# Group-normalised eight-head self-attention with 1x1 shortcut convolution and residual add

A Trainium2 kernel in raw Bass, and a series of changes to it. Each change is traced through the code, then its result is given.

For each of four batch items the kernel normalises x over groups of 16 channels, forms Q, K, V and a shortcut from fp16 high and low parts, and adds the shortcut and the gamma-weighted attention to x. Attention runs in four blocks of two heads; each block walks 6 query chunks of 384 columns and 18 key tiles, with TensorE filling `SL` with scores, ScalarE writing exponentials into the three slots of `PE32`, and VectorE and Pool writing their residuals into `PLO`. `weigh` accumulates the products with `V` in `OB`, `evacuate` copies them to `Oe`, and `weigh_by` on Pool normalises them into `attn`, which `finish` transposes and adds to the output. While one block runs, TensorE and VectorE compute the score maxima that shift the next block's softmax. Every engine traces the same `program` with its own counters in `At`, and semaphores whose thresholds come from those counters order the engines.

## The inputs

The reference program's inputs, by name, type and shape:

~~~text
x: float32 [4, 512, 48, 48]
L0_conv_Wq: float32 [512, 512]
L0_conv_Wk: float32 [512, 512]
L0_conv_Wv: float32 [512, 512]
L0_conv_Wsc: float32 [512, 512]
L0_conv_gamma: float32 [1, 512, 1, 1]
~~~

## The kernel

This version passes the check below.

~~~python
from contextlib import ExitStack
import concourse.bass as bass
from concourse import mybir
F32 = mybir.dt.float32
F16 = mybir.dt.float16
BF16 = mybir.dt.bfloat16
ALU = mybir.AluOpType
ACT = mybir.ActivationFunctionType
AX = mybir.AxisListType
P = 128
BATCH, C, N = 4, 512, 48 * 48
HEADS = 8
D = C // HEADS
CT = C // P
BLOCKS = HEADS // 2
CH = 384
NCH = N // CH
QT = CH // P
MT = N // P
V1 = 2 * D + 1
OW = V1 + 1
PB = 3
PAIR = 2 * CH
PARTS = N // PAIR
GROUP = C // 32
EPS = 1e-5
WS = 64.0
QS = 8.0
ONE = 256.0
SS = QS * QS
UNITS = NCH * MT
U_W, U_GN, U_SC, U_V, U_QK, U_SHIFT, U_FIN = 4 * CT, 2, CT * 3, MT, NCH, 1, 3
def build(nc, x, wq, wk, wv, wsc, gamma, out):
    ctx = ExitStack()
    with ctx:
        def sb(name, shape, dt):
            return ctx.enter_context(nc.sbuf_tensor(name, shape, dt))
        def sem(name):
            return ctx.enter_context(nc.semaphore(name))
        QH = sb("QH", [P, 2, 2, N], F16)
        KH = sb("KH", [P, 2, 2, N], F16)
        QB = sb("QB", [P, 2, 2, N], F16)
        KB = sb("KB", [P, 2, 2, N], F16)
        V = sb("V", [P, MT, HEADS * V1], F16)
        xh = sb("xh", [P, CT, N], F16)
        xl = sb("xl", [P, CT, N], F16)
        WT = sb("WT", [P, 4, 2, CT, C], F16)
        PE32 = sb("PE32", [P, PB, PAIR], F32)
        PLO = sb("PLO", [P, PB, PAIR], F16)
        xr = sb("xr", [P, N], F32)
        attn = sb("attn", [P, N], F32)
        Oe = sb("Oe", [P, 2, QT, V1], F32)
        gam = sb("gam", [P, C], F32)
        identf = sb("identf", [P, P], F32)
        identh = sb("identh", [P, P], F16)
        gmat = sb("gmat", [P, P], F32)
        mx3 = sb("mx3", [P, 2, MT * PARTS], F32)
        cmx = sb("cmx", [P, 2 * MT], F32)
        cneg = sb("cneg", [P, 2 * MT], F32)
        c16 = sb("c16", [P, 4 * MT], F16)
        cT = sb("cT", [4 * MT, P], F16)
        rc = sb("rc", [P, 2, QT, 1], F32)
        stat = sb("stat", [P, CT, NCH, 6], F32)
        mv = sb("mv", [P, CT, 2], F32)
        gn = sb("gn", [P, 10, CT], F32)
        gn_mean, gn_dev, gn_sq, gn_var, gn_ve, gn_root, gn_r, gn_a, gn_b, gn_rstd = (
            gn[:, i, :] for i in range(10))
        SL = [ctx.enter_context(nc.psum_tensor(f"SL{i}", [P, 2, 512], F32)) for i in range(2)]
        MX = ctx.enter_context(nc.psum_tensor("MX", [P, 2, 512], F32))
        OB = ctx.enter_context(nc.psum_tensor("OB", [P, 2, 512], F32))
        stage = PE32[:, :, :].rearrange("p a n -> p (a n)")[:, 0:2 * PAIR].bitcast(F16).rearrange(
            "p (s a n) -> p s a n", s=2, a=4)
        wnat = [t[:, :, :].rearrange("p t n -> p (t n)").bitcast(F32) for t in (xh, xl)]
        xrc = xr[:, :].rearrange("p (s n) -> p s n", s=3)
        s_const = sem("s_const")
        s_wld = sem("s_wld")
        s_gam = sem("s_gam")
        s_d = sem("s_d")
        s_hi = sem("s_hi")
        s_dfree = sem("s_dfree")
        s_score = sem("s_score")
        s_exp = sem("s_exp")
        s_rest = sem("s_rest")
        s_restp = sem("s_restp")
        s_pfree = sem("s_pfree")
        s_mx = sem("s_mx")
        s_mxf = sem("s_mxf")
        s_oe = sem("s_oe")
        s_rc = sem("s_rc")
        s_pool = sem("s_pool")
        s_post = sem("s_post")
        s_cc = sem("s_cc")
        s_ct = sem("s_ct")
        s_crow = sem("s_crow")
        s_pack = [sem(f"s_pack{i}") for i in range(2)]
        s_qk = sem("s_qk")
        s_gx = [sem(f"s_gx{i}") for i in range(2)]
        s_gd = sem("s_gd")
        s_gt = sem("s_gt")
        s_gh = sem("s_gh")
        s_gv = sem("s_gv")
        s_mark = sem("s_mark")
        s_phase = sem("s_phase")
        s_gn0 = sem("s_gn0")
        s_gn = sem("s_gn")
        s_gs = sem("s_gs")
        s_ld = [sem(f"s_ld{i}") for i in range(3)]
        s_add = sem("s_add")
        s_st = [sem(f"s_st{i}") for i in range(3)]
        block = ctx.enter_context(nc.Block())
        class At:
            def __init__(self):
                self.d = self.hi = self.blk = self.gn = self.ring = self.qk = self.mxblk = 0
            def goto_body(self, b):
                self.d = self.d + b * (U_GN + U_SC + U_V + BLOCKS * (U_QK + U_SHIFT + U_FIN))
                self.hi = self.hi + b * (U_V + BLOCKS * U_QK)
                self.blk = self.blk + b * BLOCKS
                self.gn = self.gn + b
                self.ring = self.ring + b * (BLOCKS + 4)
                self.qk = self.qk + b * BLOCKS
                self.mxblk = self.mxblk + b * BLOCKS
                return self
        def program(eng, do):
            at = At()
            do.weights(at)
            do.norm(at, 0)
            do.shortcut(at, 0)
            do.values(at)
            do.qk(at, 0)
            do.maxima(at)
            do.shift(at, 0)
            do.qk(at, 1)
            def body(b, at, last):
                for j in range(BLOCKS):
                    following = not last or j + 1 < BLOCKS
                    do.attend(at, b, j, following)
                    if following:
                        do.shift(at, (j + 1) % 2)
                    do.finish(at, b, j)
                    if j == BLOCKS - 2 and not last:
                        do.norm(at, b + 1)
                        do.shortcut(at, b + 1)
                    if j == BLOCKS - 1 and not last:
                        do.values(at)
                    if not last or j + 2 < BLOCKS:
                        do.qk(at, (j + 2) % BLOCKS)
            def placed(b):
                a = At()
                a.__dict__.update(at.__dict__)
                return a.goto_body(b)
            with eng.Fori(0, BATCH - 1) as b:
                body(b, placed(b), False)
            body(BATCH - 1, placed(BATCH - 1), True)
        def attend_chunks(eng, chunk):
            chunk(0, True)
            with eng.Fori(1, NCH) as c:
                chunk(c, False)
        def exps_before(at):
            return at.blk * UNITS
        @block.sync
        def _(sp):
            class Do:
                def weights(self, at):
                    for i, w in enumerate((wq, wk, wv, wsc)):
                        dst = wnat[i // 2][:, (i % 2) * CT * C:(i % 2 + 1) * CT * C]
                        sp.dma_start(dst.rearrange("p (t c) -> p t c", t=CT),
                                     w.rearrange("(t p) c -> p t c", p=P)).then_inc(s_wld, 16)
                    sp.dma_start(gam[:, :], gamma.partition_broadcast(P)).then_inc(s_gam, 16)
                def norm(self, at, b):
                    sp.wait_ge(s_d, at.d)
                    for s in range(3):
                        sp.wait_ge(s_st[s], 16 * at.ring)
                    for n in range(2 * CT):
                        if n >= 2:
                            sp.wait_ge(s_gd, 2 * CT * at.gn + n - 1)
                        sp.dma_start((xr, attn)[n % 2][:, :],
                                     x[bass.ds(b * C + (n % CT) * P, P), :]).then_inc(s_gx[n % 2], 16)
                    at.gn += 1
                    at.d += U_GN
                def piece(self, at, n):
                    sp.wait_ge(s_st[n % 3], 16 * (at.ring + n // 3))
                def shortcut(self, at, b):
                    def load(n):
                        self.piece(at, n)
                        sp.dma_start(xrc[:, n % 3, :], x[bass.ds(b * C + (n // 3) * P, P),
                                     (n % 3) * PAIR:(n % 3 + 1) * PAIR]).then_inc(s_ld[n % 3], 16)
                    sp.wait_ge(s_gd, 2 * CT * at.gn)
                    for n in range(3):
                        load(n)
                    for n in range(U_SC):
                        sp.wait_ge(s_add, 3 * at.ring + n + 1)
                        sp.dma_start(out[bass.ds(b * C + (n // 3) * P, P),
                                     (n % 3) * PAIR:(n % 3 + 1) * PAIR], xrc[:, n % 3, :]
                                     ).then_inc(s_st[n % 3], 16)
                        if n + 3 < U_SC:
                            load(n + 3)
                    at.ring += CT
                    at.d += U_SC
                def values(self, at):
                    at.d += U_V
                    at.hi += U_V
                def qk(self, at, j):
                    par = j % 2
                    with sp.Fori(0, NCH // 2) as a:
                        for u in range(2):
                            q0 = a * PAIR + u * CH
                            sp.wait_ge(s_qk, at.qk * NCH + a * 2 + u + 1)
                            for h in range(2):
                                hp = slice(h * D, (h + 1) * D)
                                for to, lane, part in ((QH, 0, 0), (QB, 0, 0), (KH, 0, 1), (KH, D, 1),
                                                       (QH, D, 2), (KB, 0, 3)):
                                    sp.dma_start(to[lane:lane + D, par, h, bass.ds(q0, CH)],
                                                 stage[hp, u, part, :]).then_inc(s_pack[u], 16)
                    at.qk += 1
                    at.d += U_QK
                    at.hi += U_QK
                def maxima(self, at):
                    at.mxblk += 1
                def shift(self, at, par):
                    sp.wait_ge(s_ct, at.mxblk)
                    for h in range(2):
                        for r in range(2):
                            row = (2 * r + h) * MT
                            sp.dma_start(QB[D + r:D + r + 1, par, h, :].rearrange("o (a n) -> o a n", n=P),
                                         cT[row:row + MT, :]).then_inc(s_crow, 16)
                    at.d += U_SHIFT
                def attend(self, at, b, j, following):
                    for n in range(3):
                        self.piece(at, n)
                        sp.dma_start(xrc[:, n, :], out[bass.ds(b * C + j * P, P), n * PAIR:(n + 1) * PAIR]
                                     ).then_inc(s_ld[n], 16)
                    at.blk += 1
                    at.mxblk += 1 if following else 0
                def finish(self, at, b, j):
                    for n in range(3):
                        sp.wait_ge(s_add, 3 * at.ring + n + 1)
                        sp.dma_start(out[bass.ds(b * C + j * P, P), n * PAIR:(n + 1) * PAIR],
                                     xrc[:, n, :]).then_inc(s_st[n], 16)
                    at.ring += 1
                    at.d += U_FIN
            program(sp, Do())
            for s in range(3):
                sp.wait_ge(s_st[s], 16 * BATCH * (CT + BLOCKS))
        @block.tensor
        def _(pe):
            def claim(at):
                pe.wait_ge(s_exp, exps_before(at))
                pe.wait_ge(s_dfree, at.d)
                pe.sem_inc(s_phase, 1)
            def three(dst, terms):
                n = 0
                for lhs, rhs in terms:
                    last = pe.matmul(dst, lhs, rhs, start=n == 0, stop=n == len(terms) - 1)
                    n += 1
                return last
            PARTS3 = [(0, 0), (0, 1), (1, 0)]
            xp = (xh, xl)
            class Do:
                def weights(self, at):
                    pe.wait_ge(s_const, 5)
                    pe.wait_ge(s_wld, 64)
                    for w in range(4):
                        wn = wnat[w // 2][:, (w % 2) * CT * C:(w % 2 + 1) * CT * C].rearrange(
                            "p (t c) -> p t c", t=CT)
                        for t in range(CT):
                            n = w * CT + t
                            if n >= 2:
                                pe.wait_ge(s_dfree, n - 1)
                            for o in range(CT):
                                last = pe.transpose(SL[n % 2][:, 0, o * P:(o + 1) * P],
                                                    wn[:, o, t * P:(t + 1) * P], identf[:, :])
                            last.then_inc(s_d, 1)
                    at.d += U_W
                    at.hi += U_W
                def norm(self, at, b):
                    claim(at)
                    pe.wait_ge(s_gv, 3 * at.gn + 1)
                    pe.matmul(SL[0][:, 0, 0:CT], gmat[:, :], mv[:, :, 0], start=True, stop=True).then_inc(s_d, 1)
                    pe.wait_ge(s_gv, 3 * at.gn + 2)
                    pe.matmul(SL[1][:, 0, 0:CT], gmat[:, :], gn_var, start=True, stop=True).then_inc(s_d, 1)
                    at.gn += 1
                    at.d += U_GN
                def shortcut(self, at, b):
                    pe.wait_ge(s_gd, 2 * CT * at.gn)
                    claim(at)
                    with pe.Fori(0, CT // 2) as a:
                        for n in range(6):
                            pe.wait_ge(s_dfree, at.d + a * 6 + n - 1)
                            for u in range(2):
                                q0 = (n % 3) * PAIR + u * CH
                                last = three(SL[n % 2][:, u, 0:CH], [
                                    (WT[:, 3, wp, t, bass.ds(a * 2 * P + (n // 3) * P, P)],
                                     xp[p][:, t, q0:q0 + CH]) for t in range(CT) for wp, p in PARTS3])
                            last.then_inc(s_d, 1)
                    at.ring += CT
                    at.d += U_SC
                def values(self, at):
                    claim(at)
                    with pe.Fori(0, MT // 2) as a:
                        for u in range(2):
                            pe.wait_ge(s_dfree, at.d + a * 2 + u - 1)
                            three(SL[u][:, 0, :], [
                                (xp[p][:, t, bass.ds(a * 2 * P + u * P, P)], WT[:, 2, wp, t, :])
                                for t in range(CT) for wp, p in PARTS3]).then_inc(s_d, 1)
                    at.d += U_V
                    at.hi += U_V
                def qk(self, at, j):
                    claim(at)
                    with pe.Fori(0, NCH // 2) as a:
                        for u in range(2):
                            pe.wait_ge(s_dfree, at.d + a * 2 + u - 1)
                            for w in range(2):
                                last = three(SL[u][:, w, 0:CH], [
                                    (WT[:, w, wp, t, j * P:(j + 1) * P],
                                     xp[p][:, t, bass.ds(a * PAIR + u * CH, CH)])
                                    for t in range(CT) for wp, p in PARTS3])
                            last.then_inc(s_d, 1)
                    at.qk += 1
                    at.d += U_QK
                    at.hi += U_QK
                def top(self, dst, par, c, k):
                    i, h, t = k // (2 * PARTS), k // PARTS % 2, k % PARTS
                    for u in range(2):
                        k0 = t * PAIR + u * CH
                        last = pe.matmul(dst[:, u, 0:CH], QH[:, par, h, bass.ds(c * CH + i * P, P)],
                                         KH[:, par, h, k0:k0 + CH], start=True, stop=True)
                    last.then_inc(s_mx, 1)
                def maxima(self, at):
                    for u in range(2):
                        pe.wait_ge(s_pack[u], 12 * 16 * (NCH // 2) * at.qk)
                    claim(at)
                    def chunk(c, first):
                        for k in range(MT):
                            if not (first and k < 3):
                                pe.wait_ge(s_mxf, c * MT + k - 2)
                            self.top((MX, SL[0], SL[1])[k % 3], 0, c, k)
                    attend_chunks(pe, chunk)
                    pe.wait_ge(s_mxf, UNITS)
                    at.mxblk += 1
                def shift(self, at, par):
                    claim(at)
                    pe.wait_ge(s_cc, 3 * at.mxblk)
                    pe.transpose(SL[0][0:4 * MT, 0, :].bitcast(F16)[:, 0:P], c16[:, :], identh[:, :]
                                 ).then_inc(s_d, 1)
                    at.d += U_SHIFT
                def attend(self, at, b, j, following):
                    par = j % 2
                    for u in range(2):
                        pe.wait_ge(s_pack[u], 12 * 16 * (NCH // 2) * at.qk)
                    pe.wait_ge(s_crow, 64 * at.mxblk)
                    claim(at)
                    def weigh(q, kk):
                        if kk % 3 < 2:
                            pe.wait_ge(s_rest, 12 * q + 2 * (kk // 3) + kk % 3 + 1)
                        else:
                            pe.wait_ge(s_restp, 12 * q + 2 * (kk // 3) + 2)
                        if kk == 0:
                            pe.wait_ge(s_oe, q)
                        for h in range(2):
                            v0 = (2 * j + h) * V1
                            for i in range(QT):
                                s0 = h * CH + i * P
                                acc = OB[:, h, i * OW:i * OW + V1]
                                upper = PE32[:, kk % PB, s0:s0 + P].bitcast(BF16)[:, 1:2 * P:2]
                                pe.matmul(acc, upper, V[:, kk, v0:v0 + V1], start=kk == 0 and i == 0,
                                          stop=False, skip_group_check=True)
                                last = pe.matmul(acc[:, D:V1], PLO[:, kk % PB, s0:s0 + P],
                                                 V[:, kk, v0 + D:v0 + V1], start=False,
                                                 stop=kk == MT - 1 and i == QT - 1, skip_group_check=True)
                        last.then_inc(s_pfree, 1)
                    def chunk(c, first):
                        q = at.blk * NCH + c
                        for k in range(MT):
                            if not (first and k < 2):
                                pe.wait_ge(s_exp, q * MT + k - 1)
                            for h in range(2):
                                pe.matmul(SL[k % 2][:, h, 0:CH], KH[:, par, h, k * P:(k + 1) * P],
                                          QH[:, par, h, bass.ds(c * CH, CH)], start=True, stop=False)
                                last = pe.matmul(SL[k % 2][:, h, 0:CH], KB[0:D + 2, par, h, k * P:(k + 1) * P],
                                                 QB[0:D + 2, par, h, bass.ds(c * CH, CH)],
                                                 start=False, stop=True)
                            last.then_inc(s_score, 1)
                            if following:
                                pe.wait_ge(s_mxf, (at.mxblk * NCH + c) * MT + k)
                                self.top(MX, 1 - par, c, k)
                            if k >= 2:
                                weigh(q, k - 2)
                            elif not first:
                                weigh(q - 1, MT + k - 2)
                    attend_chunks(pe, chunk)
                    for kk in (MT - 2, MT - 1):
                        weigh(at.blk * NCH + NCH - 1, kk)
                    at.blk += 1
                    at.mxblk += 1 if following else 0
                def finish(self, at, b, j):
                    claim(at)
                    pe.wait_ge(s_post, at.blk * NCH)
                    for n in range(U_FIN):
                        if n >= 2:
                            pe.wait_ge(s_dfree, at.d + n - 1)
                        for u in range(2):
                            for i in range(QT):
                                t = (n * 2 + u) * QT + i
                                last = pe.transpose(SL[n % 2][:, u, i * P:(i + 1) * P],
                                                    attn[:, t * P:(t + 1) * P], identf[:, :])
                        last.then_inc(s_d, 1)
                    at.ring += 1
                    at.d += U_FIN
            program(pe, Do())
        @block.scalar
        def _(act):
            class Do:
                def weights(self, at):
                    for n in range(U_W):
                        act.wait_ge(s_d, n + 1)
                        act.activation(WT[:, n // CT, 0, n % CT, :], SL[n % 2][:, 0, :], ACT.Copy,
                                       scale=WS).then_inc(s_hi, 1)
                    at.d += U_W
                    at.hi += U_W
                def norm(self, at, b):
                    act.wait_ge(s_gv, 3 * at.gn + 3)
                    act.activation(gn_root, gn_ve, ACT.Sqrt).then_inc(s_gs, 1)
                    for t in range(CT):
                        act.wait_ge(s_gt, CT * at.gn + t + 1)
                        act.activation(xh[:, t, :], (xr, attn)[t % 2][:, :], ACT.Copy).then_inc(s_gh, 1)
                    at.gn += 1
                    at.d += U_GN
                def shortcut(self, at, b):
                    at.ring += CT
                    at.d += U_SC
                def values(self, at):
                    with act.Fori(0, MT // 2) as a:
                        for u in range(2):
                            act.wait_ge(s_d, at.d + a * 2 + u + 1)
                            vv = V[:, bass.ds(a * 2 + u, 1), :].rearrange("p a (h x) -> p (a h) x", x=V1)
                            act.activation(vv[:, :, D:2 * D],
                                           SL[u][:, 0, :].rearrange("p (h d) -> p h d", d=D),
                                           ACT.Copy, scale=QS / WS).then_inc(s_hi, 1)
                    at.d += U_V
                    at.hi += U_V
                def qk(self, at, j):
                    act.wait_ge(s_pfree, exps_before(at))
                    with act.Fori(0, NCH // 2) as a:
                        for u in range(2):
                            act.wait_ge(s_d, at.d + a * 2 + u + 1)
                            act.wait_ge(s_pack[u], 12 * 16 * (NCH // 2 * at.qk + a))
                            act.activation(stage[:, u, 0:2, :], SL[u][:, :, 0:CH],
                                           ACT.Copy, scale=QS / WS).then_inc(s_hi, 1)
                    at.qk += 1
                    at.d += U_QK
                    at.hi += U_QK
                def maxima(self, at):
                    at.mxblk += 1
                def shift(self, at, par):
                    at.d += U_SHIFT
                def attend(self, at, b, j, following):
                    for u in range(2):
                        act.wait_ge(s_pack[u], 12 * 16 * (NCH // 2) * at.qk)
                    act.wait_ge(s_pfree, exps_before(at))
                    def evacuate(q):
                        act.wait_ge(s_pfree, (q + 1) * MT)
                        act.wait_ge(s_post, q)
                        act.activation(Oe[:, :, :, :],
                                       OB[:, :, 0:QT * OW].rearrange("p h (i x) -> p h i x", x=OW)[:, :, :, 0:V1],
                                       ACT.Copy).then_inc(s_oe, 1)
                    def chunk(c, first):
                        q = at.blk * NCH + c
                        for k in range(MT):
                            if k == 2 and not first:
                                evacuate(q - 1)
                            act.wait_ge(s_score, q * MT + k + 1)
                            if not (first and k < PB):
                                act.wait_ge(s_pfree, q * MT + k - PB + 1)
                            act.activation(PE32[:, k % PB, :].rearrange("p (h n) -> p h n", h=2),
                                           SL[k % 2][:, :, 0:CH], ACT.Exp, scale=1.0 / SS).then_inc(s_exp, 1)
                    attend_chunks(act, chunk)
                    evacuate(at.blk * NCH + NCH - 1)
                    at.blk += 1
                    at.mxblk += 1 if following else 0
                def finish(self, at, b, j):
                    at.ring += 1
                    at.d += U_FIN
            program(act, Do())
        @block.vector
        def _(dve):
            class Do:
                def weights(self, at):
                    nc.vector.memset(gn[:, :, :], 0.0).then_inc(s_gn0, 1)
                    nc.vector.memset(KB[D:D + 2, :, :, :], ONE).then_inc(s_const, 1)
                    nc.vector.memset(V[:, :, :].rearrange("p a (h x) -> p (a h) x", x=V1)[:, :, 2 * D:V1],
                                     1.0).then_inc(s_const, 1)
                    for n in range(U_W):
                        dve.wait_ge(s_hi, n + 1)
                        nc.vector.scalar_tensor_tensor(
                            out=WT[:, n // CT, 1, n % CT, :], in0=SL[n % 2][:, 0, :], scalar=WS,
                            in1=WT[:, n // CT, 0, n % CT, :], op0=ALU.mult, op1=ALU.subtract
                            ).then_inc(s_dfree, 1)
                    dve.wait_ge(s_gam, 16)
                    dve.wait_ge(s_gn0, 1)
                    nc.vector.tensor_scalar(gam[:, :], gam[:, :], 1.0 / QS, None, ALU.mult).then_inc(s_const, 1)
                    at.d += U_W
                    at.hi += U_W
                def norm(self, at, b):
                    steps = [at.gn * 9]
                    def link(ins):
                        steps[0] = steps[0] + 1
                        ins.then_inc(s_gn, 1)
                        dve.wait_ge(s_gn, steps[0])
                    tiles = (xr, attn)
                    for t in range(CT):
                        dve.wait_ge(s_gx[t % 2], 16 * (CT * at.gn + t // 2 + 1))
                        for s in range(NCH):
                            last = nc.vector.bn_stats(stat[:, t, s, :], tiles[t % 2][:, s * CH:(s + 1) * CH])
                            if s == NCH - 1:
                                last.then_inc(s_gd, 1)
                    dve.wait_ge(s_gd, 2 * CT * at.gn + CT)
                    nc.vector.tensor_copy(gn_a, gn_b)
                    for t in range(CT):
                        aggr = nc.vector.bn_aggr(mv[:, t, :], stat[:, t, :, :].rearrange("p s x -> p (s x)"))
                    aggr.then_inc(s_gv, 1)
                    dve.wait_ge(s_d, at.d + 1)
                    link(nc.vector.tensor_copy(gn_mean, SL[0][:, 0, 0:CT]))
                    link(nc.vector.tensor_tensor(gn_dev, mv[:, :, 0], gn_mean, ALU.subtract))
                    link(nc.vector.tensor_tensor(gn_sq, gn_dev, gn_dev, ALU.mult))
                    nc.vector.tensor_tensor(gn_var, gn_sq, mv[:, :, 1], ALU.add).then_inc(s_gv, 1)
                    dve.wait_ge(s_d, at.d + 2)
                    nc.vector.tensor_scalar(gn_ve, SL[1][:, 0, 0:CT], EPS, None, ALU.add).then_inc(s_gv, 1)
                    dve.wait_ge(s_gs, at.gn + 1)
                    link(nc.vector.reciprocal(gn_r, gn_root))
                    link(nc.vector.tensor_tensor(gn_a, gn_r, gn_r, ALU.mult))
                    link(nc.vector.tensor_tensor(gn_b, gn_a, gn_ve, ALU.mult))
                    link(nc.vector.tensor_scalar(gn_a, gn_b, -0.5, 1.5, ALU.mult, ALU.add))
                    link(nc.vector.tensor_tensor(gn_rstd, gn_r, gn_a, ALU.mult))
                    link(nc.vector.tensor_copy(gn_b, gn_rstd))
                    nc.vector.tensor_copy(gn_a, gn_b).then_inc(s_dfree, 2)
                    def scale(t):
                        dve.wait_ge(s_gx[t % 2], 16 * (CT * at.gn + 2 + t // 2 + 1))
                        nc.vector.tensor_scalar(tiles[t % 2][:, :], tiles[t % 2][:, :], gn_mean[:, t:t + 1],
                                                gn_rstd[:, t:t + 1], ALU.subtract, ALU.mult).then_inc(s_gt, 1)
                    scale(0)
                    for t in range(CT):
                        if t + 1 < CT:
                            scale(t + 1)
                        dve.wait_ge(s_gh, CT * at.gn + t + 1)
                        nc.vector.tensor_tensor(xl[:, t, :], tiles[t % 2][:, :], xh[:, t, :],
                                                ALU.subtract).then_inc(s_gd, 1)
                    at.gn += 1
                    at.d += U_GN
                def shortcut(self, at, b):
                    with dve.Fori(0, CT // 2) as a:
                        for n in range(6):
                            dve.wait_ge(s_ld[n % 3], 16 * (at.ring + a * 2 + n // 3 + 1))
                            dve.wait_ge(s_d, at.d + a * 6 + n + 1)
                            piece = xrc[:, n % 3, :].rearrange("p (u n) -> p u n", u=2)
                            nc.vector.scalar_tensor_tensor(
                                out=piece, in0=SL[n % 2][:, :, 0:CH], scalar=1.0 / WS, in1=piece,
                                op0=ALU.mult, op1=ALU.add).then_inc(s_add, 1)
                            dve.wait_ge(s_add, 3 * at.ring + a * 6 + n + 1)
                            dve.sem_inc(s_dfree, 1)
                    at.ring += CT
                    at.d += U_SC
                def values(self, at):
                    with dve.Fori(0, MT // 2) as a:
                        for u in range(2):
                            dve.wait_ge(s_hi, at.hi + a * 2 + u + 1)
                            vv = V[:, bass.ds(a * 2 + u, 1), :].rearrange("p a (h x) -> p (a h) x", x=V1)
                            nc.vector.scalar_tensor_tensor(
                                out=vv[:, :, 0:D], in0=SL[u][:, 0, :].rearrange("p (h d) -> p h d", d=D),
                                scalar=QS / WS, in1=vv[:, :, D:2 * D], op0=ALU.mult, op1=ALU.subtract
                                ).then_inc(s_dfree, 1)
                    at.d += U_V
                    at.hi += U_V
                def qk(self, at, j):
                    with dve.Fori(0, NCH // 2) as a:
                        for u in range(2):
                            dve.wait_ge(s_hi, at.hi + a * 2 + u + 1)
                            nc.vector.scalar_tensor_tensor(
                                out=stage[:, u, 2:4, :], in0=SL[u][:, :, 0:CH], scalar=QS / WS,
                                in1=stage[:, u, 0:2, :], op0=ALU.mult, op1=ALU.subtract).then_inc(s_qk, 1)
                            dve.wait_ge(s_qk, at.qk * NCH + a * 2 + u + 1)
                            dve.sem_inc(s_dfree, 1)
                    at.qk += 1
                    at.d += U_QK
                    at.hi += U_QK
                def top(self, src, n, c, k):
                    i, h, t = k // (2 * PARTS), k // PARTS % 2, k % PARTS
                    dve.wait_ge(s_mx, n + k + 1)
                    nc.vector.tensor_reduce(mx3[:, h, bass.ds(c * QT * PARTS + i * PARTS + t, 1)],
                                            src[:, :, 0:CH], AX.XY, ALU.max).then_inc(s_mxf, 1)
                def maxima(self, at):
                    with dve.Fori(0, NCH) as c:
                        for k in range(MT):
                            self.top((MX, SL[0], SL[1])[k % 3], c * MT, c, k)
                    at.mxblk += 1
                def shift(self, at, par):
                    n = 3 * (at.mxblk - 1)
                    dve.wait_ge(s_mxf, at.mxblk * UNITS)
                    nc.vector.tensor_reduce(cmx[:, :], mx3[:, :, :].rearrange("p h (m t) -> p (h m) t", t=PARTS),
                                            AX.X, ALU.max).then_inc(s_cc, 1)
                    dve.wait_ge(s_cc, n + 1)
                    nc.vector.tensor_scalar(c16[:, 0:2 * MT], cmx[:, :], -1.0 / ONE, None, ALU.mult).then_inc(s_cc, 1)
                    dve.wait_ge(s_cc, n + 2)
                    nc.vector.scalar_tensor_tensor(out=c16[:, 2 * MT:], in0=cmx[:, :], scalar=-1.0 / ONE,
                                                   in1=c16[:, 0:2 * MT], op0=ALU.mult, op1=ALU.subtract
                                                   ).then_inc(s_cc, 1)
                    dve.wait_ge(s_d, at.d + 1)
                    dve.wait_ge(s_crow, 64 * (at.mxblk - 1))
                    nc.vector.tensor_copy(cT[:, :], SL[0][0:4 * MT, 0, :].bitcast(F16)[:, 0:P]).then_inc(s_ct, 1)
                    dve.wait_ge(s_ct, at.mxblk)
                    dve.sem_inc(s_dfree, 1)
                    at.d += U_SHIFT
                def attend(self, at, b, j, following):
                    def chunk(c, first):
                        q = at.blk * NCH + c
                        for k in range(MT):
                            if following:
                                self.top(MX, (at.mxblk * NCH + c) * MT, c, k)
                            if k % 3 < 2:
                                dve.wait_ge(s_exp, q * MT + k + 1)
                                nc.vector.tensor_tensor(
                                    PLO[:, k % PB, :], PE32[:, k % PB, :],
                                    PE32[:, k % PB, :].bitcast(BF16)[:, 1:2 * PAIR:2],
                                    ALU.subtract).then_inc(s_rest, 1)
                            if k == 4 and not first:
                                invert(q - 1)
                    def invert(q):
                        dve.wait_ge(s_oe, q + 1)
                        nc.vector.reciprocal(rc[:, :, :, :], Oe[:, :, :, 2 * D:V1]).then_inc(s_rc, 1)
                    attend_chunks(dve, chunk)
                    invert(at.blk * NCH + NCH - 1)
                    at.blk += 1
                    at.mxblk += 1 if following else 0
                def finish(self, at, b, j):
                    for n in range(U_FIN):
                        dve.wait_ge(s_ld[n], 16 * (at.ring + 1))
                        dve.wait_ge(s_d, at.d + n + 1)
                        piece = xrc[:, n, :].rearrange("p (u n) -> p u n", u=2)
                        nc.vector.tensor_tensor(piece, SL[n % 2][:, :, 0:CH], piece, ALU.add).then_inc(s_add, 1)
                        dve.wait_ge(s_add, 3 * at.ring + n + 1)
                        dve.sem_inc(s_dfree, 1)
                    at.ring += 1
                    at.d += U_FIN
            program(dve, Do())
        @block.gpsimd
        def _(pool):
            class Do:
                def weights(self, at):
                    nc.gpsimd.memset(identf[:, :], 0.0).then_inc(s_pool, 1)
                    nc.gpsimd.memset(identh[:, :], 0.0).then_inc(s_pool, 1)
                    nc.gpsimd.memset(gmat[:, :], 1.0 / GROUP).then_inc(s_pool, 1)
                    pool.wait_ge(s_pool, 3)
                    for m in (identf, identh):
                        nc.gpsimd.affine_select(out=m[:, :], in_=m[:, :], compare_op=ALU.not_equal, fill=1.0,
                                                base=0, pattern=[[-1, P]], channel_multiplier=1
                                                ).then_inc(s_const, 1)
                    g = gmat[:, :].rearrange("p (g i) -> p g i", i=GROUP)
                    nc.gpsimd.affine_select(out=g, in_=g, compare_op=ALU.is_ge, fill=0.0, base=0,
                                            pattern=[[-GROUP, P // GROUP], [0, GROUP]], channel_multiplier=1
                                            ).then_inc(s_pool, 1)
                    pool.wait_ge(s_pool, 4)
                    nc.gpsimd.affine_select(out=g, in_=g, compare_op=ALU.is_ge, fill=0.0, base=GROUP - 1,
                                            pattern=[[GROUP, P // GROUP], [0, GROUP]], channel_multiplier=-1
                                            ).then_inc(s_const, 1)
                    at.d += U_W
                    at.hi += U_W
                def norm(self, at, b):
                    at.gn += 1
                    at.d += U_GN
                def shortcut(self, at, b):
                    at.ring += CT
                    at.d += U_SC
                def values(self, at):
                    at.d += U_V
                    at.hi += U_V
                def qk(self, at, j):
                    at.qk += 1
                    at.d += U_QK
                    at.hi += U_QK
                def maxima(self, at):
                    at.mxblk += 1
                def shift(self, at, par):
                    at.d += U_SHIFT
                def attend(self, at, b, j, following):
                    pool.wait_ge(s_d, at.d)
                    def weigh_by(q, c):
                        step = 4 + 2 * q
                        sums = Oe[:, :, :, 0:D]
                        pool.wait_ge(s_oe, q + 1)
                        nc.gpsimd.tensor_tensor(sums, sums, Oe[:, :, :, D:2 * D], ALU.add).then_inc(s_pool, 1)
                        pool.wait_ge(s_rc, q + 1)
                        pool.wait_ge(s_pool, step + 1)
                        nc.gpsimd.tensor_tensor(sums, sums, rc[:, :, :, :].to_broadcast([P, 2, QT, D]),
                                                ALU.mult).then_inc(s_pool, 1)
                        pool.wait_ge(s_pool, step + 2)
                        pool.sem_inc(s_mark, 1)
                        g = gam[:, j * P:(j + 1) * P].rearrange("p (h o d) -> p h o d", h=2, o=1)
                        nc.gpsimd.tensor_tensor(
                            attn[:, bass.ds(c * CH, CH)].rearrange("p (i h d) -> p h i d", h=2, d=D),
                            sums, g.to_broadcast([P, 2, QT, D]), ALU.mult).then_inc(s_post, 1)
                    def chunk(c, first):
                        q = at.blk * NCH + c
                        for k in range(2, MT, 3):
                            pool.wait_ge(s_exp, q * MT + k + 1)
                            for h in range(2):
                                nc.gpsimd.tensor_tensor(
                                    PLO[:, k % PB, h * CH:(h + 1) * CH], PE32[:, k % PB, h * CH:(h + 1) * CH],
                                    PE32[:, k % PB, h * CH:(h + 1) * CH].bitcast(BF16)[:, 1:2 * CH:2],
                                    ALU.subtract).then_inc(s_restp, 1)
                            if k == 8 and not first:
                                weigh_by(q - 1, c - 1)
                    attend_chunks(pool, chunk)
                    weigh_by(at.blk * NCH + NCH - 1, NCH - 1)
                    at.blk += 1
                    at.mxblk += 1 if following else 0
                def finish(self, at, b, j):
                    at.ring += 1
                    at.d += U_FIN
            pool.wait_ge(s_gam, 16)
            program(pool, Do())
def kernel(x, L0_conv_Wq, L0_conv_Wk, L0_conv_Wv, L0_conv_Wsc, L0_conv_gamma):
    import numpy as np
    import concourse.bacc as bacc
    from concourse.bass_utils import run_bass_kernel_spmd
    nc = bacc.Bacc("TRN2", target_bir_lowering=False, num_devices=1, dynamic_dma_scratch_size=1024)
    arrays = {
        "x": np.ascontiguousarray(x).reshape(BATCH * C, N),
        "wq": np.ascontiguousarray(L0_conv_Wq),
        "wk": np.ascontiguousarray(L0_conv_Wk),
        "wv": np.ascontiguousarray(L0_conv_Wv),
        "wsc": np.ascontiguousarray(L0_conv_Wsc),
        "gamma": np.ascontiguousarray(L0_conv_gamma).reshape(C),
    }
    args = [nc.dram_tensor(k, a.shape, F32, kind="ExternalInput").ap() for k, a in arrays.items()]
    out = nc.dram_tensor("out", (BATCH * C, N), F32, kind="ExternalOutput").ap()
    build(nc, *args, out)
    r = run_bass_kernel_spmd(nc, [arrays], core_ids=[0])
    return r.results[0]["out"].reshape(np.shape(x))
~~~

## The check

Each version is built for the chip and then run in the instruction-level simulator with its race detector on. The run must end, and the outputs must be finite and agree with the reference within bounds. A version can fail by a data race (a PSUM bank conflict among them), a semaphore race, a deadlock, NaN or inf, wrong values, a read of memory that it has not written, or a refusal by the build. The simulator fills memory that was never written with NaN and refuses most reads of bytes that still belong to an earlier tile.

## Change 1, to the kernel above

~~~diff
--- before.py
+++ after.py
@@ -243,8 +243,9 @@
                 sp.wait_ge(s_st[s], 16 * BATCH * (CT + BLOCKS))
         @block.tensor
         def _(pe):
-            def claim(at):
-                pe.wait_ge(s_exp, exps_before(at))
+            def claim(at, exps=True):
+                if exps and not (isinstance(at.blk, int) and at.blk == 0):
+                    pe.wait_ge(s_exp, exps_before(at))
                 pe.wait_ge(s_dfree, at.d)
                 pe.sem_inc(s_phase, 1)
             def three(dst, terms):
~~~

The change gives `claim` an `exps` flag, left at its default everywhere, and omits its `s_exp` wait when `at.blk` is the Python integer zero. Two things are to be checked: whether every omitted wait has a threshold of zero, and whether claims traced inside the batch `Fori` keep the `s_exp` wait that protects `SL` from being overwritten before the exponentials have read it.

`exps_before(at)` returns `at.blk * UNITS`, and `UNITS` is 6 * 18 = 108. `At()` starts `blk` at integer 0, and the prologue of `program` calls `norm`, `shortcut`, `values`, `qk`, `maxima`, `shift` and `qk` on it before any `attend` raises it. Their claims asked for `s_exp` at 0, which holds from the start. The new test requires `at.blk == 0`, so the product it skips is zero wherever it fires; `pe.wait_ge(s_dfree, at.d)` and the `s_phase` increment stay.

Inside `eng.Fori(0, BATCH - 1)`, `goto_body` sets `self.blk + b * BLOCKS` from the loop variable, which is an expression and no Python integer, so the `s_exp` wait is still traced. After block 0's `attend`, the claim in `finish` asks for 108, which is all 6 * 18 activations that read `SL`, before the transposes overwrite it. The last body starts with `blk` equal to 12, which is an integer but not zero, so its claims wait for 1296 or more. The per-tile wait `pe.wait_ge(s_exp, q * MT + k - 1)` is untouched.

Verdict: it passes the check.

Result: the version passed the check.

## Change 2, on top of change 1

~~~diff
--- before.py
+++ after.py
@@ -168,8 +168,9 @@
                     sp.dma_start(gam[:, :], gamma.partition_broadcast(P)).then_inc(s_gam, 16)
                 def norm(self, at, b):
                     sp.wait_ge(s_d, at.d)
-                    for s in range(3):
-                        sp.wait_ge(s_st[s], 16 * at.ring)
+                    if not isinstance(b, int):
+                        for s in range(3):
+                            sp.wait_ge(s_st[s], 16 * at.ring)
                     for n in range(2 * CT):
                         if n >= 2:
                             sp.wait_ge(s_gd, 2 * CT * at.gn + n - 1)
@@ -178,6 +179,8 @@
                     at.gn += 1
                     at.d += U_GN
                 def piece(self, at, n):
+                    if isinstance(at.ring, int) and at.ring + n // 3 == 0:
+                        return
                     sp.wait_ge(s_st[n % 3], 16 * (at.ring + n // 3))
                 def shortcut(self, at, b):
                     def load(n):
@@ -349,13 +352,13 @@
                     for u in range(2):
                         pe.wait_ge(s_pack[u], 12 * 16 * (NCH // 2) * at.qk)
                     pe.wait_ge(s_crow, 64 * at.mxblk)
-                    claim(at)
-                    def weigh(q, kk):
+                    claim(at, exps=False)
+                    def weigh(q, kk, first=False):
                         if kk % 3 < 2:
                             pe.wait_ge(s_rest, 12 * q + 2 * (kk // 3) + kk % 3 + 1)
                         else:
                             pe.wait_ge(s_restp, 12 * q + 2 * (kk // 3) + 2)
-                        if kk == 0:
+                        if kk == 0 and not first:
                             pe.wait_ge(s_oe, q)
                         for h in range(2):
                             v0 = (2 * j + h) * V1
@@ -385,7 +388,7 @@
                                 pe.wait_ge(s_mxf, (at.mxblk * NCH + c) * MT + k)
                                 self.top(MX, 1 - par, c, k)
                             if k >= 2:
-                                weigh(q, k - 2)
+                                weigh(q, k - 2, first)
                             elif not first:
                                 weigh(q - 1, MT + k - 2)
                     attend_chunks(pe, chunk)
@@ -395,7 +398,7 @@
                     at.mxblk += 1 if following else 0
                 def finish(self, at, b, j):
                     claim(at)
-                    pe.wait_ge(s_post, at.blk * NCH)
+                    pe.wait_ge(s_post, at.blk * NCH + 1)
                     for n in range(U_FIN):
                         if n >= 2:
                             pe.wait_ge(s_dfree, at.d + n - 1)
@@ -457,10 +460,9 @@
                 def attend(self, at, b, j, following):
                     for u in range(2):
                         act.wait_ge(s_pack[u], 12 * 16 * (NCH // 2) * at.qk)
-                    act.wait_ge(s_pfree, exps_before(at))
                     def evacuate(q):
                         act.wait_ge(s_pfree, (q + 1) * MT)
-                        act.wait_ge(s_post, q)
+                        act.wait_ge(s_post, q + 1)
                         act.activation(Oe[:, :, :, :],
                                        OB[:, :, 0:QT * OW].rearrange("p h (i x) -> p h i x", x=OW)[:, :, :, 0:V1],
                                        ACT.Copy).then_inc(s_oe, 1)
~~~

The change drops several waits at block starts, among them `s_pfree` in the scalar `attend`, and adds one to the `s_post` thresholds in `evacuate` and `finish`. Two things are to be checked: whether `weigh` in a block's first chunk is ordered after the preceding `evacuate` has read `OB`, and whether `s_post` can reach `q + 1` before `evacuate(q)` has run.

In a block's first chunk the skipped wait asked for `s_oe` at `at.blk * NCH`. For block 0 that is zero. For a later block TensorE must first pass the previous `finish`, which waits on `s_post`; `weigh_by` raises `s_post` only after `pool.wait_ge(s_oe, q + 1)`, and only `evacuate(q)` raises `s_oe`. Passing `finish` therefore implies that `OB` was read. The scalar `s_pfree` wait is zero in block 0 and otherwise repeats the count of the previous closing `evacuate`.

`s_post` starts at 0 and its only increment is in `weigh_by`. In chunk 1 at `k == 2` the scalar engine reaches `evacuate(0)` and waits for `s_post` at 1, having issued 18 + 2 = 20 exponentials. Pool's `weigh_by(0, 0)` stands at `k == 8` of chunk 1, but Pool already waits at `k = 2` for `s_exp` 21. TensorE waits in `weigh(1, 0)` for `s_oe` 1, which only `evacuate(0)` supplies, and VectorE waits for the `s_mx` of `k = 3`. The circle is closed. `finish` would ask for 7 after six calls, a second fault, but it lies behind this `attend`.

Verdict: it deadlocks.

Result: the version deadlocked.

~~~text
DeadlockException: Deadlock detected!
simulate(): machine quiescent with 32 timeline(s) still parked — deadlock:
  core 0 I-11743: parked on SemWait { wait: SyncWait { sync_type: semaphore, id: 116, ant_name: Some("s_post"), wait_mode: sem_ge_reg, wait_value: None, wait_reg: Some("Activation_tmp_11723") }, receive_overhead_ns: 8 }
  core 0 I-11745: parked on DeviceAcquire { device: Engine { engine: Activation, component: WAIT_STAGE }, role: OTHER, parts: DeviceParts { mask: 65535, mode: 0 } }
  core 0 I-17170: parked on SemWait { wait: SyncWait { sync_type: semaphore, id: 107, ant_name: Some("s_exp"), wait_mode: sem_ge_reg, wait_value: None, wait_reg: Some("Pool_tmp_17167") }, receive_overhead_ns: 35 }
[cut]
~~~

## Change 3, to the kernel above

~~~diff
--- before.py
+++ after.py
@@ -62,6 +62,7 @@
         rc = sb("rc", [P, 2, QT, 1], F32)
         stat = sb("stat", [P, CT, NCH, 6], F32)
         mv = sb("mv", [P, CT, 2], F32)
+        credit = sb("credit", [P, 2], F32)
         gn = sb("gn", [P, 10, CT], F32)
         gn_mean, gn_dev, gn_sq, gn_var, gn_ve, gn_root, gn_r, gn_a, gn_b, gn_rstd = (
             gn[:, i, :] for i in range(10))
@@ -329,13 +330,11 @@
                     for u in range(2):
                         pe.wait_ge(s_pack[u], 12 * 16 * (NCH // 2) * at.qk)
                     claim(at)
-                    def chunk(c, first):
+                    with pe.Fori(0, NCH) as c:
                         for k in range(MT):
-                            if not (first and k < 3):
-                                pe.wait_ge(s_mxf, c * MT + k - 2)
+                            pe.wait_ge(s_mxf, c * MT + k)
                             self.top((MX, SL[0], SL[1])[k % 3], 0, c, k)
-                    attend_chunks(pe, chunk)
-                    pe.wait_ge(s_mxf, UNITS)
+                    pe.wait_ge(s_mxf, UNITS + 2)
                     at.mxblk += 1
                 def shift(self, at, par):
                     claim(at)
@@ -381,7 +380,7 @@
                                                  start=False, stop=True)
                             last.then_inc(s_score, 1)
                             if following:
-                                pe.wait_ge(s_mxf, (at.mxblk * NCH + c) * MT + k)
+                                pe.wait_ge(s_mxf, (at.mxblk * NCH + c) * MT + k + 2)
                                 self.top(MX, 1 - par, c, k)
                             if k >= 2:
                                 weigh(q, k - 2)
@@ -439,7 +438,7 @@
                     at.d += U_V
                     at.hi += U_V
                 def qk(self, at, j):
-                    act.wait_ge(s_pfree, exps_before(at))
+                    act.wait_ge(s_pfree, exps_before(at) + PB)
                     with act.Fori(0, NCH // 2) as a:
                         for u in range(2):
                             act.wait_ge(s_d, at.d + a * 2 + u + 1)
@@ -456,9 +455,8 @@
                 def attend(self, at, b, j, following):
                     for u in range(2):
                         act.wait_ge(s_pack[u], 12 * 16 * (NCH // 2) * at.qk)
-                    act.wait_ge(s_pfree, exps_before(at))
                     def evacuate(q):
-                        act.wait_ge(s_pfree, (q + 1) * MT)
+                        act.wait_ge(s_pfree, (q + 1) * MT + PB)
                         act.wait_ge(s_post, q)
                         act.activation(Oe[:, :, :, :],
                                        OB[:, :, 0:QT * OW].rearrange("p h (i x) -> p h i x", x=OW)[:, :, :, 0:V1],
@@ -469,8 +467,7 @@
                             if k == 2 and not first:
                                 evacuate(q - 1)
                             act.wait_ge(s_score, q * MT + k + 1)
-                            if not (first and k < PB):
-                                act.wait_ge(s_pfree, q * MT + k - PB + 1)
+                            act.wait_ge(s_pfree, q * MT + k + 1)
                             act.activation(PE32[:, k % PB, :].rearrange("p (h n) -> p h n", h=2),
                                            SL[k % 2][:, :, 0:CH], ACT.Exp, scale=1.0 / SS).then_inc(s_exp, 1)
                     attend_chunks(act, chunk)
@@ -594,7 +591,7 @@
                     at.mxblk += 1
                 def shift(self, at, par):
                     n = 3 * (at.mxblk - 1)
-                    dve.wait_ge(s_mxf, at.mxblk * UNITS)
+                    dve.wait_ge(s_mxf, at.mxblk * UNITS + 2)
                     nc.vector.tensor_reduce(cmx[:, :], mx3[:, :, :].rearrange("p h (m t) -> p (h m) t", t=PARTS),
                                             AX.X, ALU.max).then_inc(s_cc, 1)
                     dve.wait_ge(s_cc, n + 1)
@@ -661,6 +658,8 @@
                     nc.gpsimd.affine_select(out=g, in_=g, compare_op=ALU.is_ge, fill=0.0, base=GROUP - 1,
                                             pattern=[[GROUP, P // GROUP], [0, GROUP]], channel_multiplier=-1
                                             ).then_inc(s_const, 1)
+                    nc.gpsimd.memset(credit[:, 0:1], 0.0).then_inc(s_pfree, PB)
+                    nc.gpsimd.memset(credit[:, 1:2], 0.0).then_inc(s_mxf, 2)
                     at.d += U_W
                     at.hi += U_W
                 def norm(self, at, b):
~~~

The change adds two `credit` memsets that raise `s_pfree` by `PB` and `s_mxf` by two, shifts thresholds on both semaphores, and removes first-chunk special cases and a wait in `attend`. Two things are to be checked: whether each `s_mxf` wait in `maxima` and `attend` guarantees the bank's previous reduction has finished, and whether every `s_pfree` wait, including `evacuate`'s, counts the initial `PB`.

Step `k` of `maxima` writes `(MX, SL[0], SL[1])[k % 3]`, last used at `k - 3`, so `c * 18 + k - 2` reductions must be done. `pe.wait_ge(s_mxf, c * MT + k)` minus the credit of two is that number, and the threshold in `attend` minus two covers every earlier reduction of `MX`. The credit memset, however, follows Pool's last `s_const` increment, so `pe.wait_ge(s_const, 5)` does not cover it. At `c = 0, k = 1` TensorE waits for `s_mxf` at 1. Pool's credit meets it, and so does VectorE's first reduction, which needs only `s_mx` at 1 from `top` at `k = 0`. Nothing puts that reduction after the wait. On a chip the bank stays safe, since any sum of `k` contains at least `k - 2` reductions.

The prologue's `qk` waits for `s_pfree` at 0 + 3, which only Pool can supply before any `weigh`. `evacuate` adds `PB`, and each exponential gets `q * 18 + k - 2` weighs, enough for its slot. That place holds; a wait for `s_mxf` that either of two unordered engines can meet is a semaphore race.

Verdict: it fails with a semaphore race.

Result: the version failed with a semaphore race.

~~~text
SemaphoreRace: DVE (I-13677) increments semaphore 112:s_mxf from 2 to 3 and is not ordered after PE (I-2175)'s wait for it >= 1, which can be met by Pool (I-17153) (incremented it to 2) and also by this update: on hardware the wait may pass after either.
~~~

## Change 4, on top of change 1

~~~diff
--- before.py
+++ after.py
@@ -178,6 +178,8 @@
                     at.gn += 1
                     at.d += U_GN
                 def piece(self, at, n):
+                    if isinstance(at.ring, int) and at.ring + n // 3 == 0:
+                        return
                     sp.wait_ge(s_st[n % 3], 16 * (at.ring + n // 3))
                 def shortcut(self, at, b):
                     def load(n):
@@ -349,8 +351,8 @@
                     for u in range(2):
                         pe.wait_ge(s_pack[u], 12 * 16 * (NCH // 2) * at.qk)
                     pe.wait_ge(s_crow, 64 * at.mxblk)
-                    claim(at)
-                    def weigh(q, kk):
+                    claim(at, exps=False)
+                    def weigh(q, kk, first=False):
                         if kk % 3 < 2:
                             pe.wait_ge(s_rest, 12 * q + 2 * (kk // 3) + kk % 3 + 1)
                         else:
@@ -605,7 +607,8 @@
                                                    in1=c16[:, 0:2 * MT], op0=ALU.mult, op1=ALU.subtract
                                                    ).then_inc(s_cc, 1)
                     dve.wait_ge(s_d, at.d + 1)
-                    dve.wait_ge(s_crow, 64 * (at.mxblk - 1))
+                    if not (isinstance(at.mxblk, int) and at.mxblk == 1):
+                        dve.wait_ge(s_crow, 64 * (at.mxblk - 1))
                     nc.vector.tensor_copy(cT[:, :], SL[0][0:4 * MT, 0, :].bitcast(F16)[:, 0:P]).then_inc(s_ct, 1)
                     dve.wait_ge(s_ct, at.mxblk)
                     dve.sem_inc(s_dfree, 1)
@@ -648,6 +651,7 @@
                 def weights(self, at):
                     nc.gpsimd.memset(identf[:, :], 0.0).then_inc(s_pool, 1)
                     nc.gpsimd.memset(identh[:, :], 0.0).then_inc(s_pool, 1)
+                    nc.gpsimd.memset(rc[:, :, :, :], 0.0).then_inc(s_post, 1)
                     nc.gpsimd.memset(gmat[:, :], 1.0 / GROUP).then_inc(s_pool, 1)
                     pool.wait_ge(s_pool, 3)
                     for m in (identf, identh):
~~~

The change omits some start-up waits, drops the `s_exp` wait from the claim in `attend`, and adds an `rc` memset that increments `s_post`. Two things are to be checked: whether score matmuls write `SL` only after the previous block's exponentials have read it, and whether the `s_post` waits in `evacuate` and `finish` guarantee that the required `weigh_by` calls have completed.

`claim(at, exps=False)` in `attend` no longer asks for `s_exp` at `at.blk * 108`. For block 0 that number is zero. For every later block TensorE first passes the preceding `finish`, whose `claim(at)` runs after `at.blk += 1` and asks for the same count. `SL` has been read by then, so this place holds.

`s_post` now gets one increment from the `rc` memset besides one per `weigh_by`. `evacuate(q)` waits for `q`, one call short, but its `s_pfree` wait needs the last `weigh` of chunk `q` and so `s_restp` at `12 * q + 12`. Those Pool subtracts follow `weigh_by(q - 1)`, and the Trainium skill, "GPSIMD Engine Reference", has each core finish its share before the next instruction, so `Oe` is safe.

`finish` of block 0 waits for `s_post` at 6, which the memset and five calls supply. `weigh_by(5, 5)`, Pool's last work in `attend`, writes `attn` columns 1920 to 2303 and brings the seventh increment. The transposes with `n = 2, u = 1` read `t` = 15 to 17, the same columns, with nothing ordering them after that write.

Verdict: it fails with a data race.

Result: the version failed with a data race.

~~~text
RaceCondition: Single-core race (core 0)
READ(attn) without proper synchronization with prior op WRITE(attn) which is Pool instruction #104, but this READ is only synchronized with Pool instructions through #101.
Prior Instruction I-17277 :  PL TensorTensor out=[dt.float32@attn_set+1920:[[2304, 128], [64, 2], [128, 3], [1, 64]]] in=[dt.float32@Oe_set:[[774, 128], [129, 6], [1, 64]], dt.float32@gam_set:[[512, 128], [64, 2], [0, 3], [1, 64]]] op=AluOpType.mult  update:S[s_post]++1
Current Instruction I-3548 :  PE Matmult out=[dt.float32@SL0_set+512:[[1024, 128], [1, 128]]] in=[dt.float32@identf_set:[[128, 128], [1, 128]], dt.float32@attn_set+1920:[[2304, 128], [1, 128]]] start_tensor_calc=True stop_tensor_calc=True is_transpose=True tile_size=(128, 128) tile_position=(0, 0) 
~~~

## Change 5, to the kernel above

~~~diff
--- before.py
+++ after.py
@@ -62,6 +62,7 @@
         rc = sb("rc", [P, 2, QT, 1], F32)
         stat = sb("stat", [P, CT, NCH, 6], F32)
         mv = sb("mv", [P, CT, 2], F32)
+        credit = sb("credit", [P, 2], F32)
         gn = sb("gn", [P, 10, CT], F32)
         gn_mean, gn_dev, gn_sq, gn_var, gn_ve, gn_root, gn_r, gn_a, gn_b, gn_rstd = (
             gn[:, i, :] for i in range(10))
@@ -329,13 +330,11 @@
                     for u in range(2):
                         pe.wait_ge(s_pack[u], 12 * 16 * (NCH // 2) * at.qk)
                     claim(at)
-                    def chunk(c, first):
+                    with pe.Fori(0, NCH) as c:
                         for k in range(MT):
-                            if not (first and k < 3):
-                                pe.wait_ge(s_mxf, c * MT + k - 2)
+                            pe.wait_ge(s_mxf, c * MT + k)
                             self.top((MX, SL[0], SL[1])[k % 3], 0, c, k)
-                    attend_chunks(pe, chunk)
-                    pe.wait_ge(s_mxf, UNITS)
+                    pe.wait_ge(s_mxf, UNITS + 2)
                     at.mxblk += 1
                 def shift(self, at, par):
                     claim(at)
@@ -381,7 +380,7 @@
                                                  start=False, stop=True)
                             last.then_inc(s_score, 1)
                             if following:
-                                pe.wait_ge(s_mxf, (at.mxblk * NCH + c) * MT + k)
+                                pe.wait_ge(s_mxf, (at.mxblk * NCH + c) * MT + k + 2)
                                 self.top(MX, 1 - par, c, k)
                             if k >= 2:
                                 weigh(q, k - 2)
@@ -439,7 +438,7 @@
                     at.d += U_V
                     at.hi += U_V
                 def qk(self, at, j):
-                    act.wait_ge(s_pfree, exps_before(at))
+                    act.wait_ge(s_pfree, exps_before(at) + PB)
                     with act.Fori(0, NCH // 2) as a:
                         for u in range(2):
                             act.wait_ge(s_d, at.d + a * 2 + u + 1)
@@ -469,8 +468,7 @@
                             if k == 2 and not first:
                                 evacuate(q - 1)
                             act.wait_ge(s_score, q * MT + k + 1)
-                            if not (first and k < PB):
-                                act.wait_ge(s_pfree, q * MT + k - PB + 1)
+                            act.wait_ge(s_pfree, q * MT + k + 1)
                             act.activation(PE32[:, k % PB, :].rearrange("p (h n) -> p h n", h=2),
                                            SL[k % 2][:, :, 0:CH], ACT.Exp, scale=1.0 / SS).then_inc(s_exp, 1)
                     attend_chunks(act, chunk)
@@ -594,7 +592,7 @@
                     at.mxblk += 1
                 def shift(self, at, par):
                     n = 3 * (at.mxblk - 1)
-                    dve.wait_ge(s_mxf, at.mxblk * UNITS)
+                    dve.wait_ge(s_mxf, at.mxblk * UNITS + 2)
                     nc.vector.tensor_reduce(cmx[:, :], mx3[:, :, :].rearrange("p h (m t) -> p (h m) t", t=PARTS),
                                             AX.X, ALU.max).then_inc(s_cc, 1)
                     dve.wait_ge(s_cc, n + 1)
@@ -661,6 +659,8 @@
                     nc.gpsimd.affine_select(out=g, in_=g, compare_op=ALU.is_ge, fill=0.0, base=GROUP - 1,
                                             pattern=[[GROUP, P // GROUP], [0, GROUP]], channel_multiplier=-1
                                             ).then_inc(s_const, 1)
+                    nc.gpsimd.memset(credit[:, 0:1], 0.0).then_inc(s_pfree, PB)
+                    nc.gpsimd.memset(credit[:, 1:2], 0.0).then_inc(s_mxf, 2)
                     at.d += U_W
                     at.hi += U_W
                 def norm(self, at, b):
~~~

The change adds `credit` memsets that raise `s_pfree` by `PB` and `s_mxf` by two, edits thresholds on both semaphores, and removes first-chunk exceptions. Two things are to be checked: whether the `s_pfree` wait in `evacuate` guarantees that all `MT` `weigh` steps into `OB` have finished, and whether each `s_mxf` wait guarantees that the bank about to be overwritten has been reduced.

`evacuate` keeps `act.wait_ge(s_pfree, (q + 1) * MT)` although the memset has already put `PB` = 3 into `s_pfree`. At the end of block 0, `evacuate(5)` waits for 108, which 3 credits and 105 weighs reach. The weighs for `kk` 15, 16 and 17 may then still write `OB` while ScalarE reads it. That is a real fault, but it lies in `attend`, and `program` calls `do.maxima` earlier.

In `maxima`, step `k` reuses the bank of step `k - 3`, and `pe.wait_ge(s_mxf, c * MT + k)` less two credits is `c * 18 + k - 2` reductions, the needed count. The source of the credits decides. The memset stands after Pool's last `s_const` increment, so no wait of TensorE's `weights` covers it. At `c = 0, k = 1` TensorE waits for 1. Pool's credit meets that, and VectorE's first reduction, released by `s_mx` at 1 from step 0, can meet it too and is not ordered after the wait. One wait can thus pass on either of two unordered engines, a semaphore race. On a chip this wait alone would be harmless, because a value of `k` always contains at least `k - 2` reductions.

Verdict: it fails with a semaphore race.

Result: the version failed with a semaphore race.

~~~text
SemaphoreRace: DVE (I-13679) increments semaphore 112:s_mxf from 2 to 3 and is not ordered after PE (I-2175)'s wait for it >= 1, which can be met by Pool (I-17155) (incremented it to 2) and also by this update: on hardware the wait may pass after either.
~~~

## Change 6, to the kernel above

~~~diff
--- before.py
+++ after.py
@@ -604,7 +604,8 @@
                                                    in1=c16[:, 0:2 * MT], op0=ALU.mult, op1=ALU.subtract
                                                    ).then_inc(s_cc, 1)
                     dve.wait_ge(s_d, at.d + 1)
-                    dve.wait_ge(s_crow, 64 * (at.mxblk - 1))
+                    if not (isinstance(at.mxblk, int) and at.mxblk == 1):
+                        dve.wait_ge(s_crow, 64 * (at.mxblk - 1))
                     nc.vector.tensor_copy(cT[:, :], SL[0][0:4 * MT, 0, :].bitcast(F16)[:, 0:P]).then_inc(s_ct, 1)
                     dve.wait_ge(s_ct, at.mxblk)
                     dve.sem_inc(s_dfree, 1)
@@ -647,6 +648,7 @@
                 def weights(self, at):
                     nc.gpsimd.memset(identf[:, :], 0.0).then_inc(s_pool, 1)
                     nc.gpsimd.memset(identh[:, :], 0.0).then_inc(s_pool, 1)
+                    nc.gpsimd.memset(rc[:, :, :, :], 0.0).then_inc(s_post, 1)
                     nc.gpsimd.memset(gmat[:, :], 1.0 / GROUP).then_inc(s_pool, 1)
                     pool.wait_ge(s_pool, 3)
                     for m in (identf, identh):
~~~

The change omits the vector engine's `s_crow` wait in the first `shift` and adds a pool memset of `rc` that increments `s_post`. Two things are to be checked: whether the `rc` memset is ordered before the first reciprocal in `invert` writes `rc`, and whether the `s_post` waits in `evacuate` and `finish` guarantee that `weigh_by` has finished with `Oe` and filled `attn`.

The `rc` memset is issued on Pool during `weights`. The first reciprocal, in `invert(0)`, waits for `s_oe` at 1 from `evacuate(0)`, which waits for `s_pfree` at 18; the eighteenth `weigh` needs `s_restp` at 12. Those twelve Pool subtracts come after the memset, and the Trainium skill, "GPSIMD Engine Reference", has each core finish its share of one instruction before starting the next. The memset precedes the reciprocal. The omitted `s_crow` threshold is 64 * (1 - 1) = 0.

`s_post` counts the memset as well as the `weigh_by` calls, while its waits are unchanged. `evacuate(q)` passes one call early by that count, yet `weigh_by(q - 1)` lies before chunk `q`'s last subtracts on Pool, which its `s_pfree` wait requires, so `Oe` is free.

`pe.wait_ge(s_post, at.blk * NCH)` in `finish` has no such cover. In block 0 it asks for 6: one memset and five calls. The sixth call, `weigh_by(5, 5)`, fills `attn[:, 1920:2304]` after all of the block's Pool subtracts. The transposes of `t` = 15 to 17 read exactly those columns and can start before they are written.

Verdict: it fails with a data race.

Result: the version failed with a data race.

~~~text
RaceCondition: Single-core race (core 0)
READ(attn) without proper synchronization with prior op WRITE(attn) which is Pool instruction #104, but this READ is only synchronized with Pool instructions through #101.
Prior Instruction I-17297 :  PL TensorTensor out=[dt.float32@attn_set+1920:[[2304, 128], [64, 2], [128, 3], [1, 64]]] in=[dt.float32@Oe_set:[[774, 128], [129, 6], [1, 64]], dt.float32@gam_set:[[512, 128], [64, 2], [0, 3], [1, 64]]] op=AluOpType.mult  update:S[s_post]++1
Current Instruction I-3561 :  PE Matmult out=[dt.float32@SL0_set+512:[[1024, 128], [1, 128]]] in=[dt.float32@identf_set:[[128, 128], [1, 128]], dt.float32@attn_set+1920:[[2304, 128], [1, 128]]] start_tensor_calc=True stop_tensor_calc=True is_transpose=True tile_size=(128, 128) tile_position=(0, 0) 
~~~
